# Dynamic expert-mixed convolution with group normalisation and wavelet-domain channel mixing

A Trainium2 kernel in raw Bass, and a series of changes to it. Each change is traced through the code, then its result is given.

For each of 16 images the sync engine loads chunks of the next image and stores finished output, while the tensor engine convolves the current image into PSUM banks 6 and 7, eight rows at a time, with attention-mixed expert weights. The result is kept in `x1` as an fp16 high part and an fp16 remainder; its channel sums and squares give a second group normalisation. Two units of 32 channels then pass through a wavelet transform, two mixing products on the bands and the inverse transform, with the scalar engine writing most high parts and the vector and pool engines the remainders. Working buffers such as `Z`, `R`, `L`, `I` and `O` have two slots each. Handovers between engines are ordered by counting semaphores; in the image loop their expected values are computed from the image, unit and step.

## The inputs

The reference program's inputs, by name, type and shape:

~~~text
x: float32 [16, 64, 112, 112]
L0_conv_conv_w: float32 [4, 64, 64, 3, 3]
L0_conv_att_w1: float32 [16, 64]
L0_conv_att_w2: float32 [4, 16]
L1_conv_w1: float32 [2, 4, 16, 16]
L1_conv_w2: float32 [2, 4, 16, 16]
L1_conv_b1: float32 [2, 4, 16]
L1_conv_b2: float32 [2, 4, 16]
~~~

## The kernel

This version passes the check below. Parts that the changes do not touch are left out, as marked.

~~~python
import concourse.bass as bass
from concourse import mybir
from contextlib import ExitStack
import numpy as np
B, C, H, W = 16, 64, 112, 112
NEXP = 4
HID = 16
HW = H * W
PC = 32
UNITS = C // PC
HALF = H // 2
GROUP_N = 2 * HW
WP = W + 2
ROWS = 8
NCONV = H // ROWS
TAPS = 9 * C
NS1 = PC // 2
JG = 2
NG = W // (4 * JG)
NB = 3
ZW = NB * H
RW = NB * HALF
EG = 4
NE = PC // EG
CH = 8
NCH = HALF // CH
CK = CH * W
RB = NB * 64
S5 = 5.0
EPS = 1e-5
def _constants():
# ... lines 32 to 38 left out
    def matrix(f):
        n, p = H, (len(f) - 1) // 2
        m = np.zeros((n, n))
        for o in range(n):
            for t, v in enumerate(f):
                k = o + t - p
                k = -1 - k if k < 0 else (2 * n - 1 - k if k >= n else k)
                m[k, o] += v
        return m
    H0, H1, G0, G1 = (matrix(f) for f in (h0, h1, g0, g1))
    P = H0 @ G0
    def split(m):
        hi = m.astype(np.float16)
        return hi, (m - hi.astype(np.float64)).astype(np.float16)
# ... lines 53 to 87 left out
    c["m1s"] = np.tile(c["m1s"], (2, 1)).astype(np.float32)
# ... lines 89 to 95 left out
    c["diag"] = (ch[:, None] == np.arange(C)[None]).astype(np.float32)
    pg = (np.arange(UNITS)[None] * PC + (np.arange(128) % PC)[:, None]) // 2
    c["pick"] = (pg[:, :, None] == np.arange(C // 2)).astype(np.float32).reshape(128, UNITS * C // 2)
    c["half"] = np.full((128, 1), -0.5, np.float32)
    return c, dict(mix=float(h0.sum() * h1.sum()), hh=float(h1.sum() ** 2), low=float((h0.sum() * g0.sum()) ** 2))
CONSTS, SUMS = _constants()
def dynconv_dtcwt_kernel(nc, A, out):
    fp32, fp16 = mybir.dt.float32, mybir.dt.float16
    ALU, ACT, AX = mybir.AluOpType, mybir.ActivationFunctionType, mybir.AxisListType
    ctx = ExitStack()
    with ctx:
        def sb(name, shape, dt):
            return ctx.enter_context(nc.sbuf_tensor(name, shape, dt))
        loads = ("colf", "rowf", "lowf", "icol", "ilh", "ihh", "b2u", "b2v", "m1s", "m2s", "selg", "selc", "diag",
                 "pick", "half", "b1", "b2", "aw1", "aw2", "cw")
        k = {name: sb("k_" + name, list(A[name].shape), A[name].dtype) for name in loads}
        m1w = sb("m1w", [128, UNITS, 2, 2, 128], fp16)
        m2w = sb("m2w", [128, UNITS, 2, 128], fp16)
        b2U = sb("b2U", [64, C // EG, H], fp16)
        ones16 = sb("ones16", [128, 128], fp16)
# ... lines 116 to 118 left out
        xs = sb("xs", [128, H + 2, WP], fp16)
        x1 = sb("x1", [W, 2, H, C], fp16)
        T = sb("T", [H, 2, 2, W, PC], fp16)
        Y2 = sb("Y2", [128, 2, 2, W, PC], fp16)
        Y1 = sb("Y1", [128, 2, W, PC], fp16)
        zt = sb("zt", [128, JG, ZW], fp32)
        Z = sb("Z", [128, 2, 2, JG, ZW], fp16)
        rt = sb("rt", [128, 2 * JG, NB, HALF], fp32)
        R = sb("R", [128, 2, 2, 2 * JG, RB], fp16)
        lt = sb("lt", [H, EG, W], fp32)
        L = sb("L", [H, 2, 2, EG * W], fp16)
        ib = sb("ib", [W, 2 * EG * 2 * H], fp32)
        I = ib[:].bitcast(fp16).rearrange("p (s a c l h) -> p s a c l h", s=2, a=2, c=EG, l=2)
        sq = ib[:, 0:2 * ROWS * C].rearrange("p (s n) -> p s n", s=2)
        acc = ib[:, 2 * ROWS * C:3 * ROWS * C]
        O = sb("O", [H, 2, EG, W], fp32)
        wc = sb("wc", [128, TAPS], fp32)
        w16 = sb("w16", [128, 2, TAPS], fp16)
        bst = sb("bst", [128, 2 * NCH, 6], fp32)
        sm = sb("sm", [128, 32], fp32)
        gst = sb("gst", [128, 8, C // 2], fp32)
        junk = sb("junk", [128, C // 2], fp32)
        rrow = sb("rrow", [128, C], fp32)
        crow = sb("crow", [128, C], fp32)
        scol = sb("scol", [128, UNITS, 4], fp32)
        m0d = sb("m0d", [C, C], fp32)
        hb = k["m2s"][0:HID, :]
        MEAN, EX2, GM, GE2, CM, VAR, RS, POOL, SD = (sm[:, i:i + 1] for i in range(9))
        LOG, MX, NMX, SUM, RSUM, EXPD, AW = (sm[:, 10:14], sm[:, 14:15], sm[:, 15:16], sm[:, 16:17], sm[:, 17:18],
                                             sm[:, 20:24], sm[:, 24:28])
        TM = sm[:, 9:10]
        PS = ctx.enter_context(nc.psum_tensor("PS", [128, 8, 512], fp32))
        names = """consts_in bst_done pads setup_chain chunk_norm chunk_hi chunk_lo
            a_chain moments groups pow0_in pow0 pooled att1 att1_s logits logit_max expd w_ready
            conv_done x1_lo sq_done acc_done sumsq_done m0_diag g_chain pow1_in pow1
            s1_done t_hi t_lo s2_done z_full z_hi z_lo m1_done r_full r_hi r_lo m2_done y_hi y_lo
            low_done l_full l_hi l_lo i1_done i_hi i_lo f_done o_ready""".split()
        S = {n: ctx.enter_context(nc.semaphore(n)) for n in names}
        xc_in = [ctx.enter_context(nc.semaphore(f"xc_in{s}")) for s in range(2)]
        xs_in = [ctx.enter_context(nc.semaphore(f"xs_in{s}")) for s in range(2)]
        o_out = [ctx.enter_context(nc.semaphore(f"o_out{s}")) for s in range(2)]
        block = ctx.enter_context(nc.Block())
        def bands(slot, part):
            return R[:, slot, part, :, :].rearrange("p j (b n) -> p j b n", b=NB)[:, :, :, 0:HALF]
        xin = A["x"].rearrange("b c (f n) -> b f c n", f=2)
        outv = out.rearrange("b c h w -> b h c w")
        A_LINKS, G_LINKS, N_SETUP = 15, 15, UNITS * 9 + (C // EG) * 4
        XS_CHUNKS = (NCH - NCH // 2, NCH // 2)
        def pairs(eng, first, last, body, unroll=2):
            with eng.Fori(0, (last - first) // unroll) as t:
                for o in range(unroll):
                    body(t * unroll + (first + o), o, t)
        @block.sync
        def _(sp):
            def load_chunk(n, q):
                for f in range(2):
                    c0 = (q % NCH) * CK
                    sp.dma_start(xc[64 * f:64 * f + 64, q % 2, :],
                                 xin[bass.ds(n, 1), f, :, c0:c0 + CK].rearrange("a c n -> (a c) n"))\
                      .then_inc(xc_in[q % 2], 16)
            def measure_loads(n, nn, first):
                for q in range(NCH + 1):
                    if q >= 2:
                        sp.wait_ge(S["bst_done"], nn * 2 * NCH + 2 * (q - 1))
                    elif not first:
                        sp.wait_ge(S["chunk_lo"], nn * NCH - 1 + q)
                    load_chunk(n, q)
            def stack_chunk(nn, q):
                sp.wait_ge(S["chunk_lo"], nn * NCH + q + 1)
                for part in range(2):
                    for f in range(2):
                        r0 = 1 + f * HALF + q * CH
                        sp.dma_start(xs[64 * part:64 * part + 64, r0:r0 + CH, :],
                                     xring[64 * f:64 * f + 64, q % 2, part, :, :]).then_inc(xs_in[q % 2], 16)
            def split_loads(n, nn):
                sp.wait_ge(S["bst_done"], (nn + 1) * 2 * NCH)
                load_chunk(n, NCH + 1)
                for q in range(NCH + 2, 2 * NCH):
                    stack_chunk(nn, q - NCH - 2)
                    load_chunk(n, q)
                stack_chunk(nn, NCH - 2)
                stack_chunk(nn, NCH - 1)
            def store(n, u, p):
                def one(e, o, t):
                    sp.wait_ge(S["o_ready"], u * NE + e + 1)
                    sp.dma_start(outv[bass.ds(n, 1), :, bass.ds(e * EG + p * PC, EG), :].rearrange("a h c w -> (a h) c w"),
                                 O[:, o % 2, :, :]).then_inc(o_out[o % 2], 16)
                pairs(sp, 0, NE, one)
            for name in loads:
                sp.dma_start(k[name][:], A[name]).then_inc(S["consts_in"], 16)
            sp.dma_start(zt[:, :, :].rearrange("p a b -> p (a b)")[:, 0:512], A["m1raw"]).then_inc(S["consts_in"], 16)
            sp.dma_start(rt[:, :, :, :].rearrange("p a b c -> p (a b c)")[:, 0:256], A["m2raw"]).then_inc(S["consts_in"], 16)
            sp.wait_ge(S["pads"], 3)
            measure_loads(0, 0, True)
            split_loads(0, 0)
            with sp.Fori(0, B) as b:
                nxt = (b + 1) % B
                measure_loads(nxt, b + 1, False)
                store(b, b * UNITS, 0)
                split_loads(nxt, b + 1)
                store(b, b * UNITS + 1, 1)
            for s in range(2):
                sp.wait_ge(xs_in[s], (B + 1) * 64 * XS_CHUNKS[s])
                sp.wait_ge(o_out[s], B * UNITS * (NE // 2) * 16)
        @block.tensor
        def _(pe):
            mm = nc.tensor.matmul
            HI_LO = ((0, 0), (0, 1), (1, 0))
            def x1_channel(part, ch):
                return x1[:, part, :, bass.ds(ch, 1)].rearrange("p h c -> p (h c)")
            def group_moments(nn):
                pe.wait_ge(S["moments"], nn + 1)
                mm(PS[:, 6, 0:2], k["selg"][:], sm[:, 0:2], start=True, stop=True)
                mm(PS[:, 6, 2:3], k["selc"][:], sm[:, 0:1], start=True, stop=True).then_inc(S["groups"], 1)
            def attention_hidden(nn):
                pe.wait_ge(S["pooled"], nn + 1)
                mm(PS[0:HID, 6, 4:5], k["aw1"][:], POOL[0:C, :], start=True, stop=True).then_inc(S["att1"], 1)
            def attention_logits(nn):
                pe.wait_ge(S["att1_s"], nn + 1)
                mm(PS[:, 6, 8:8 + NEXP], hb, k["aw2"][:], start=True, stop=True).then_inc(S["logits"], 1)
            def channel_sums(kk, first=False, last=False):
                for part in range(2):
                    mm(PS[:, 0, :], ones16[0:W, :], x1[:, part, bass.ds(kk * ROWS, ROWS), :],
                       start=first and part == 0, stop=last and part == 1, skip_group_check=True)
            def conv_bank(kk, slot):
                n, last = 0, 6 * (ROWS + 2) - 1
                for row in range(ROWS + 2):
                    lo, hi = max(row - 2, 0), min(row, ROWS - 1)
                    for dx in range(3):
                        w0 = (dx * 3 + lo - (row - 2)) * C
                        for part in range(2):
                            i = mm(PS[0:W, 6 + slot, lo * C:(hi + 1) * C],
                                   xs[:, bass.ds(kk * ROWS + row, 1), dx:dx + W].rearrange("p a w -> p (a w)"),
                                   w16[:, part, w0:w0 + (hi - lo + 1) * C], start=(n == 0), stop=(n == last),
                                   skip_group_check=True)
                            n += 1
                i.then_inc(S["conv_done"], 1)
            def column_step(u, p, s, slot, reuse):
                if reuse:
                    pe.wait_ge(S["t_hi"], u * NS1 + s - 1)
                    pe.wait_ge(S["t_lo"], u * NS1 + s - 1)
# ... lines 260 to 268 left out
                i.then_inc(S["s1_done"], 1)
            def row_step(u, g, reuse):
                if reuse:
                    pe.wait_ge(S["z_full"], u * NG + g)
                f = k["rowf"]
                for jp in range(JG):
                    st = [[T[:, part, lh, bass.ds(g * (4 * JG) + 4 * jp, 4), :].rearrange("p a c -> p (a c)")
                           for part in range(2)] for lh in range(2)]
                    o = PS[:, jp, :]
# ... lines 278 to 283 left out
                i.then_inc(S["s2_done"], 1)
            def mix1(u, p, g, slot, reuse):
                pe.wait_ge(S["z_hi"], u * NG + g + 1)
                pe.wait_ge(S["z_lo"], u * NG + g + 1)
                if reuse:
                    pe.wait_ge(S["r_full"], u * NG + g)
                n = 0
# ... lines 291 to 297 left out
                i.then_inc(S["m1_done"], 1)
            def mix2(u, p, g, slot, reuse):
                pe.wait_ge(S["r_hi"], u * NG + g + 1)
                pe.wait_ge(S["r_lo"], u * NG + g + 1)
                if reuse:
# ... lines 303 to 312 left out
                i.then_inc(S["m2_done"], 1)
            def low_step(u, p, e, reuse):
                if reuse:
                    pe.wait_ge(S["l_full"], u * NE + e)
                for c in range(EG):
                    for n, (dpart, f) in enumerate(((0, 336), (0, 448), (1, 336))):
                        i = mm(PS[0:H, 4, 112 * c:112 * c + 112], x1_channel(dpart, e * EG + (p * PC + c)),
                               k["colf"][:, f:f + 112], start=(n == 0), stop=(n == 2))
                i.then_inc(S["low_done"], 1)
            def inverse_rows(u, e, reuse):
                if reuse:
                    pe.wait_ge(S["i_hi"], u * NE + e)
                    pe.wait_ge(S["i_lo"], u * NE + e)
                for c in range(EG):
                    a, ch = 224 * (c % 2), e * EG + c
# ... lines 328 to 331 left out
                    for hp in range(2):
                        for dpart, f in HI_LO:
                            i = mm(PS[0:W, c // 2, a + 112:a + 224],
                                   Y2[:, dpart, hp, :, bass.ds(ch, 1)].rearrange("p w c -> p (w c)"),
                                   k["ihh"][:, f * 224 + hp * 112:f * 224 + hp * 112 + 112], start=(n == 0), stop=(n == 5))
                            n += 1
                i.then_inc(S["i1_done"], 1)
            def inverse_cols(u, p, e, slot, reuse):
                pe.wait_ge(S["l_hi"], u * NE + e + 1)
                pe.wait_ge(S["l_lo"], u * NE + e + 1)
                pe.wait_ge(S["i_hi"], u * NE + e + 1)
                pe.wait_ge(S["i_lo"], u * NE + e + 1)
                if reuse:
                    pe.wait_ge(S["o_ready"], u * NE + e)
                o = PS[0:H, 5, 0:EG * W]
                mm(o, b2U[:, bass.ds(e + p * NE, 1), :].rearrange("p a h -> p (a h)"), k["b2v"][:], start=True,
                   stop=False, skip_group_check=True)
                for dpart, f in HI_LO:
# ... lines 350 to 360 left out
            def forward(u, p):
                column_step(u, p, 0, 0, False)
                column_step(u, p, 1, 1, False)
                pairs(pe, 2, NS1, lambda s, o, t: column_step(u, p, s, o, True))
            def mixing(u, p):
                pe.wait_ge(S["t_hi"], (u + 1) * NS1)
# ... lines 367 to 369 left out
                mix1(u, p, 0, 0, False)
                def step(g, o, t):
                    row_step(u, g, True)
                    mix1(u, p, g - 1, (o + 1) % 2, True)
                    mix2(u, p, g - 2, o, True)
# ... lines 375 to 379 left out
                mix2(u, p, 1, 1, True)
                pairs(pe, 4, NG, step)
                mix1(u, p, NG - 1, 1, True)
                mix2(u, p, NG - 2, 0, True)
                mix2(u, p, NG - 1, 1, True)
            def inverse(u, p):
# ... lines 386 to 388 left out
                inverse_rows(u, 0, False)
                def step(e, slot, reuse):
                    low_step(u, p, e + 1, True)
                    inverse_rows(u, e + 1, True)
                    inverse_cols(u, p, e, slot, reuse)
                step(0, 0, False)
                step(1, 1, True)
                pairs(pe, 2, NE - 2, lambda e, o, t: step(e, o, True))
                step(NE - 2, 0, True)
                inverse_cols(u, p, NE - 1, 1, True)
            pe.wait_ge(S["setup_chain"], N_SETUP)
            group_moments(0)
            attention_hidden(0)
            attention_logits(0)
            with pe.Fori(0, B) as b:
                u0, u1 = b * UNITS, b * UNITS + 1
                pe.wait_ge(S["w_ready"], b + 1)
                for s in range(2):
                    pe.wait_ge(xs_in[s], (b + 1) * (64 * XS_CHUNKS[s]))
                conv_bank(0, 0)
                conv_bank(1, 1)
                pe.wait_ge(S["x1_lo"], b * NCONV + 1)
                channel_sums(0, first=True)
                def conv(kk, o, t):
                    conv_bank(kk, o)
                    pe.wait_ge(S["x1_lo"], b * NCONV + kk)
                    channel_sums(kk - 1)
                pairs(pe, 2, NCONV, conv)
                pe.wait_ge(S["x1_lo"], (b + 1) * NCONV)
                channel_sums(NCONV - 1, last=True)
                pe.wait_ge(S["m0_diag"], b + 1)
                mm(PS[:, 5, 0:C], ones32[0:C, :], m0d[:], start=True, stop=True)
                pe.wait_ge(S["acc_done"], (b + 1) * NCONV)
                mm(PS[:, 1, :], ones32[:], acc, start=True, stop=True).then_inc(S["sumsq_done"], 1)
                forward(u0, 0)
                mixing(u0, 0)
                group_moments(b + 1)
                inverse(u0, 0)
                forward(u1, 1)
                attention_hidden(b + 1)
                mixing(u1, 1)
                attention_logits(b + 1)
                inverse(u1, 1)
        @block.scalar
        def _(act):
            copy = nc.scalar.copy
            def conv(b, kk, slot, reuse):
                act.wait_ge(S["conv_done"], b * NCONV + kk + 1)
                copy(x1[:, 0, bass.ds(kk * ROWS, ROWS), :].rearrange("p r c -> p (r c)"), PS[0:W, 6 + slot, :])
                if reuse:
                    act.wait_ge(S["acc_done"], b * NCONV + kk - 1)
                nc.scalar.activation(sq[:, slot, :], PS[0:W, 6 + slot, :], ACT.Square).then_inc(S["sq_done"], 1)
            def t_hi(u, s, o, t):
                act.wait_ge(S["s1_done"], u * NS1 + s + 1)
                copy(T[:, 0, :, :, bass.ds(s * 2, 2)].rearrange("p l w c -> p c (l w)"),
                     PS[0:H, 2 + o, 0:448].rearrange("p (c n) -> p c n", c=2)).then_inc(S["t_hi"], 1)
            def z_full(u, p, g, reuse=True):
                act.wait_ge(S["s2_done"], u * NG + g + 1)
                if reuse:
                    act.wait_ge(S["z_lo"], u * NG + g)
                nc.scalar.activation(zt[:, :, 0:224], PS[:, 0:2, 0:224], ACT.Identity, bias=scol[:, p, 1:2],
                                     scale=scol[:, p, 0:1])
                nc.scalar.activation(zt[:, :, 224:336], PS[:, 0:2, 224:336], ACT.Identity, bias=scol[:, p, 2:3],
                                     scale=scol[:, p, 0:1]).then_inc(S["z_full"], 1)
            def r_full(u, p, g, reuse=True):
                act.wait_ge(S["m1_done"], u * NG + g + 1)
                if reuse:
                    act.wait_ge(S["r_lo"], u * NG + g)
                nc.scalar.activation(rt[:, :, :, :].rearrange("p (j q) b i -> p q j (b i)", j=JG),
                                     PS[:, 2:4, 0:JG * RW].rearrange("p q (j n) -> p q j n", j=JG), ACT.Relu,
                                     bias=k["b1"][:, p:p + 1]).then_inc(S["r_full"], 1)
            def y_hi(u, g):
                act.wait_ge(S["m2_done"], u * NG + g + 1)
                w = bass.ds(g * (4 * JG), 4 * JG)
                copy(Y2[:, 0, :, w, :].rearrange("p q w c -> p q (w c)"),
                     PS[:, 4, :].rearrange("p (q n) -> p q n", q=2))
                copy(Y1[:, 0, w, :].rearrange("p w c -> p (w c)"), PS[:, 7, 0:256]).then_inc(S["y_hi"], 1)
            def l_hi(u, e, slot, reuse):
                act.wait_ge(S["l_full"], u * NE + e + 1)
                if reuse:
                    act.wait_ge(S["f_done"], u * NE + e - 1)
                copy(L[:, slot, 0, :], lt[:, :, :].rearrange("p c w -> p (c w)")).then_inc(S["l_hi"], 1)
            def i_hi(u, e, slot):
                act.wait_ge(S["i1_done"], u * NE + e + 1)
                copy(I[:, slot, 0, :, :, :].rearrange("p (a c) l h -> p a (c l h)", a=2), PS[0:W, 0:2, 0:448])\
                    .then_inc(S["i_hi"], 1)
            def ring_hi(nn, q, slot, xslot, stacked):
                act.wait_ge(S["chunk_norm"], nn * NCH + q + 1)
                if stacked is not None:
                    act.wait_ge(xs_in[slot], (nn * XS_CHUNKS[slot] + stacked) * 64)
                copy(xring[:, slot, 0, :, 1:1 + W], xc[:, xslot, :].rearrange("p (r w) -> p r w", r=CH))\
                    .then_inc(S["chunk_hi"], 1)
            def mixing(u, p, nn):
# ... lines 482 to 484 left out
                if p == 1:
                    ring_hi(nn, 0, 0, 1, None)
                def step(g, o, t):
                    z_full(u, p, g)
                    r_full(u, p, g - 1)
                    y_hi(u, g - 2)
                    if p == 1 and o % 2 == 1:
                        e = o // 2
                        ring_hi(nn, t * 2 + 1 + e, 1 - e, e, t + e)
                pairs(act, 2, NG, step, unroll=4)
                r_full(u, p, NG - 1)
                y_hi(u, NG - 2)
                y_hi(u, NG - 1)
            def inverse(u, p):
                l_hi(u, 0, 0, False)
                i_hi(u, 0, 0)
                l_hi(u, 1, 1, False)
                i_hi(u, 1, 1)
                def step(e, o, t):
                    l_hi(u, e, o, True)
                    i_hi(u, e, o)
                pairs(act, 2, NE, step)
            def expo(nn):
                act.wait_ge(S["logit_max"], nn + 1)
                nc.scalar.activation(EXPD, LOG, ACT.Exp, bias=NMX, accum_out=SUM).then_inc(S["expd"], 1)
# ... lines 510 to 512 left out
            with act.Fori(0, B) as b:
# ... lines 514 to 516 left out
                for p in range(UNITS):
                    u = b * UNITS + p
                    pairs(act, 0, NS1, lambda s, o, t: t_hi(u, s, o, t))
                    if p == 0:
                        act.wait_ge(S["g_chain"], (b + 1) * G_LINKS)
                    mixing(u, p, b + 1)
                    if p == 1:
# ... lines 524 to 526 left out
        def _(dve):
            v = nc.vector
            def tt(o, a, b_, op):
                return v.tensor_tensor(o, a, b_, op)
            def chain(name, per, nn):
                state = [0]
                def link(ins):
                    state[0] += 1
                    ins.then_inc(S[name], 1)
                    dve.wait_ge(S[name], nn * per + state[0])
                return link, state
            def measure(nn, g, slot, half, count):
                if half == 0:
                    dve.wait_ge(xc_in[slot], (nn * NCH + count) * 32)
                v.bn_stats(bst[:, bass.ds(g, 1), :].rearrange("p a n -> p (a n)"),
                           xc[:, slot, half * (CK // 2):(half + 1) * (CK // 2)]).then_inc(S["bst_done"], 1)
            def normalise(nn, slot, count):
                dve.wait_ge(xc_in[slot], (nn * NCH + count) * 32)
                v.tensor_scalar(xc[:, slot, :], xc[:, slot, :], GM, RS, ALU.subtract, ALU.mult)\
                    .then_inc(S["chunk_norm"], 1)
            def part1(nn, link):
                dve.wait_ge(S["bst_done"], (nn + 1) * 2 * NCH)
                link(v.bn_aggr(sm[:, 0:2], bst[:, :, :].rearrange("p a n -> p (a n)")))
                v.scalar_tensor_tensor(EX2, MEAN, MEAN, EX2, ALU.mult, ALU.add).then_inc(S["moments"], 1)
            def part2(nn, link):
                dve.wait_ge(S["groups"], nn + 1)
                link(v.tensor_copy(sm[:, 2:5], PS[:, 6, 0:3]))
                link(v.scalar_tensor_tensor(TM, GM, GM, GE2, ALU.mult, ALU.subtract))
                link(v.tensor_scalar(TM, TM, -1.0, 0.0, ALU.mult, ALU.max))
                v.tensor_scalar_add(VAR, TM, EPS).then_inc(S["pow0_in"], 1)
                dve.wait_ge(S["pow0"], nn + 1)
                link(tt(SD, VAR, RS, ALU.mult))
                v.tensor_scalar(POOL, CM, GM, RS, ALU.subtract, ALU.mult).then_inc(S["pooled"], 1)
            def part4(nn, link):
                dve.wait_ge(S["att1"], nn + 1)
                v.tensor_scalar(hb, PS[0:HID, 6, 4:5].to_broadcast([HID, 128]), 0.0, None, ALU.max)\
                    .then_inc(S["att1_s"], 1)
# ... lines 564 to 579 left out
            def gn1(b):
                link, state = chain("g_chain", G_LINKS, b)
                G = [gst[:, i, :] for i in range(8)]
                dve.wait_ge(S["sumsq_done"], b + 1)
                for i in range(2):
                    link(v.tensor_reduce(G[i], PS[:, i, :].rearrange("p (r g c) -> p g r c", r=ROWS, c=2), AX.XY, ALU.add))
                link(v.tensor_scalar_mul(G[2], G[0], 1.0 / GROUP_N))
                link(tt(G[3], G[2], G[2], ALU.mult))
                link(v.scalar_tensor_tensor(G[4], G[1], 1.0 / GROUP_N, G[3], ALU.mult, ALU.subtract))
                v.tensor_scalar(G[5], G[4], 0.0, EPS, ALU.max, ALU.add).then_inc(S["pow1_in"], 1)
                dve.wait_ge(S["pow1"], b + 1)
                link(tt(G[7], G[2], G[6], ALU.mult))
                link(v.tensor_copy(rrow[:].rearrange("p (g c) -> p g c", c=2),
                                   G[6].unsqueeze(2).to_broadcast([128, C // 2, 2])))
                link(v.tensor_scalar_mul(G[3], G[7], -SUMS["low"]))
                link(tt(crow[:].rearrange("p (g c) -> p g c", c=2), PS[:, 5, 0:C].rearrange("p (g c) -> p g c", c=2),
                        G[3].unsqueeze(2).to_broadcast([128, C // 2, 2]), ALU.add))
                for p in range(UNITS):
                    for i, (src, scale) in enumerate(((G[6], 1.0 / (S5 * S5)), (G[7], -SUMS["mix"]), (G[7], -SUMS["hh"]))):
                        link(v.scalar_tensor_tensor(junk[:], src, scale, k["pick"][:, p * 32:p * 32 + 32], ALU.mult,
                                                    ALU.mult, accum_out=scol[:, p, i:i + 1]))
                dve.nop(nofuse=True)
                return state
            def conv(b, kk, slot):
                dve.wait_ge(S["sq_done"], b * NCONV + kk + 1)
                r = bass.ds(kk * ROWS, ROWS)
                tt(x1[:, 1, r, :].rearrange("p r c -> p (r c)"), PS[0:W, 6 + slot, :],
                   x1[:, 0, r, :].rearrange("p r c -> p (r c)"), ALU.subtract).then_inc(S["x1_lo"], 1)
            def t_lo(u, s, o):
                dve.wait_ge(S["t_hi"], u * NS1 + s + 1)
                hi, lo = (T[:, i, :, :, bass.ds(s * 2, 2)].rearrange("p l w c -> p c (l w)") for i in range(2))
                tt(lo, PS[0:H, 2 + o, 0:448].rearrange("p (c n) -> p c n", c=2), hi, ALU.subtract).then_inc(S["t_lo"], 1)
            def z_hi(u, g, slot, reuse=True):
                dve.wait_ge(S["z_full"], u * NG + g + 1)
                if reuse:
                    dve.wait_ge(S["m1_done"], u * NG + g - 1)
                v.tensor_copy(Z[:, slot, 0, :, :], zt[:, :, :]).then_inc(S["z_hi"], 1)
            def r_hi(u, g, slot, reuse=True):
                dve.wait_ge(S["r_full"], u * NG + g + 1)
                if reuse:
                    dve.wait_ge(S["m2_done"], u * NG + g - 1)
                v.tensor_copy(bands(slot, 0), rt[:, :, :, :]).then_inc(S["r_hi"], 1)
            def y_lo(u, g):
                dve.wait_ge(S["y_hi"], u * NG + g + 1)
                w = bass.ds(g * (4 * JG), 4 * JG)
                hi, lo = (Y2[:, i, :, w, :].rearrange("p q w c -> p q (w c)") for i in range(2))
                tt(lo, PS[:, 4, :].rearrange("p (q n) -> p q n", q=2), hi, ALU.subtract)
                hi, lo = (Y1[:, i, w, :].rearrange("p w c -> p (w c)") for i in range(2))
                tt(lo, PS[:, 7, 0:256], hi, ALU.subtract).then_inc(S["y_lo"], 1)
            def l_full(u, p, e, reuse=True):
                dve.wait_ge(S["low_done"], u * NE + e + 1)
                if reuse:
                    dve.wait_ge(S["l_lo"], u * NE + e)
                tt(lt[:, :, :], PS[0:H, 4, 0:EG * W].rearrange("p (c w) -> p c w", c=EG),
                   rrow[0:H, bass.ds(e * EG + p * PC, EG)].unsqueeze(2).to_broadcast([H, EG, W]), ALU.mult)\
                    .then_inc(S["l_full"], 1)
            def i_lo(u, e, slot):
                dve.wait_ge(S["i_hi"], u * NE + e + 1)
                hi, lo = (I[:, slot, i, :, :, :].rearrange("p (a c) l h -> p a (c l h)", a=2) for i in range(2))
                tt(lo, PS[0:W, 0:2, 0:448], hi, ALU.subtract).then_inc(S["i_lo"], 1)
            def output(u, p, e, slot, used):
                dve.wait_ge(S["f_done"], u * NE + e + 1)
                dve.wait_ge(o_out[slot], (u * (NE // 2) + used) * 16)
                v.scalar_tensor_tensor(O[:, slot, :, :], PS[0:H, 5, 0:EG * W].rearrange("p (c w) -> p c w", c=EG),
                                       1.0 / (S5 * S5), crow[0:H, bass.ds(e * EG + p * PC, EG)].unsqueeze(2)
                                       .to_broadcast([H, EG, W]), ALU.mult, ALU.add).then_inc(S["o_ready"], 1)
            def mixing(u, p, nn):
                z_hi(u, 0, 0, False)
                z_hi(u, 1, 1, False)
                r_hi(u, 0, 0, False)
                if p == 0:
                    measure(nn, 0, 0, 0, 1)
                    measure(nn, 1, 0, 1, 1)
                else:
                    normalise(nn, 1, 4)
                def step(g, o, t):
                    z_hi(u, g, o % 2)
                    r_hi(u, g - 1, (o + 1) % 2, True)
                    y_lo(u, g - 2)
                    e = o // 2
                    if p == 0:
                        measure(nn, g, 1 - e, o % 2, t + 1 + e)
                    elif o % 2 == 0:
                        normalise(nn, e, t + 5)
                pairs(dve, 2, NG, step, unroll=4)
                r_hi(u, NG - 1, 1)
                y_lo(u, NG - 2)
                y_lo(u, NG - 1)
            def inverse(u, p):
                l_full(u, p, 0, False)
                i_lo(u, 0, 0)
                def step(e, slot, used):
                    l_full(u, p, e + 1)
                    i_lo(u, e + 1, 1 - slot)
                    output(u, p, e, slot, used)
                pairs(dve, 0, NE - 2, lambda e, o, t: step(e, o, t))
                step(NE - 2, 0, NE // 2 - 1)
                output(u, p, NE - 1, 1, NE // 2 - 1)
            v.memset(ones16[:], 1.0)
            v.memset(ones32[:], 1.0)
# ... lines 680 to 683 left out
            def slink(ins):
                n_setup[0] += 1
                ins.then_inc(S["setup_chain"], 1)
                dve.wait_ge(S["setup_chain"], n_setup[0])
            dve.wait_ge(S["consts_in"], 16 * (len(loads) + 2))
            raw = zt[:, :, :].rearrange("p a b -> p (a b)")
            raw2 = rt[:, :, :, :].rearrange("p a b c -> p (a b c)")
            for p in range(UNITS):
                for hp in range(2):
                    a = (p * 2 + hp) * 128
# ... lines 694 to 717 left out
            assert state[0] == A_LINKS
            with dve.Fori(0, B) as b:
                link, state = chain("a_chain", A_LINKS, b + 1)
                v.tensor_scalar(m0d[:], k["diag"][0:C, :], GM[0:C, :], None, ALU.mult).then_inc(S["m0_diag"], 1)
                pairs(dve, 0, NCONV, lambda kk, o, t: conv(b, kk, o))
                gs = gn1(b)
                assert gs[0] == G_LINKS
                for p in range(UNITS):
                    u = b * UNITS + p
                    pairs(dve, 0, NS1, lambda s, o, t: t_lo(u, s, o))
                    if p == 1:
                        part4(b + 1, link)
# ... lines 730 to 739 left out
        def _(pool):
            v = nc.gpsimd
            def conv(b, kk, slot, first=False):
                pool.wait_ge(S["sq_done"], b * NCONV + kk + 1)
                if first:
                    v.tensor_copy(acc, sq[:, slot, :]).then_inc(S["acc_done"], 1)
                else:
                    pool.wait_ge(S["acc_done"], b * NCONV + kk)
                    v.tensor_tensor(acc, acc, sq[:, slot, :], ALU.add).then_inc(S["acc_done"], 1)
            def power(done, ready, n, o, a, e):
                pool.wait_ge(S[ready], n + 1)
                v.tensor_tensor(o, a, e, ALU.pow).then_inc(S[done], 1)
            def z_lo(u, g, slot):
                pool.wait_ge(S["z_hi"], u * NG + g + 1)
                v.tensor_tensor(Z[:, slot, 1, :, :], zt[:, :, :], Z[:, slot, 0, :, :], ALU.subtract)\
                    .then_inc(S["z_lo"], 1)
            def r_lo(u, g, slot):
                pool.wait_ge(S["r_hi"], u * NG + g + 1)
                v.tensor_tensor(bands(slot, 1), rt[:, :, :, :], bands(slot, 0), ALU.subtract).then_inc(S["r_lo"], 1)
            def ring_lo(nn, q, slot, xslot):
                pool.wait_ge(S["chunk_hi"], nn * NCH + q + 1)
                v.tensor_tensor(xring[:, slot, 1, :, 1:1 + W], xc[:, xslot, :].rearrange("p (r w) -> p r w", r=CH),
                                xring[:, slot, 0, :, 1:1 + W], ALU.subtract).then_inc(S["chunk_lo"], 1)
            def mixing(u, p, nn):
                z_lo(u, 0, 0)
                z_lo(u, 1, 1)
                r_lo(u, 0, 0)
                if p == 1:
                    ring_lo(nn, 0, 0, 1)
                def step(g, o, t):
                    z_lo(u, g, o % 2)
                    r_lo(u, g - 1, (o + 1) % 2)
                    if p == 1 and o % 2 == 1:
                        e = o // 2
                        ring_lo(nn, t * 2 + 1 + e, 1 - e, e)
                pairs(pool, 2, NG, step, unroll=4)
                r_lo(u, NG - 1, 1)
            def l_lo(u, e, slot):
                pool.wait_ge(S["l_hi"], u * NE + e + 1)
                v.tensor_tensor(L[:, slot, 1, :], lt[:, :, :].rearrange("p c w -> p (c w)"), L[:, slot, 0, :],
                                ALU.subtract).then_inc(S["l_lo"], 1)
            v.memset(xs[:, :, :].rearrange("p r w -> p (r w)"), 0.0).then_inc(S["pads"], 1)
            power("pow0", "pow0_in", 0, RS, VAR, k["half"][:])
            for q in range(NCH):
                ring_lo(0, q, q % 2, (q + 1) % 2)
            with pool.Fori(0, B) as b:
                conv(b, 0, 0, True)
                conv(b, 1, 1)
                pairs(pool, 2, NCONV, lambda kk, o, t: conv(b, kk, o))
                power("pow1", "pow1_in", b, gst[:, 6, :], gst[:, 5, :], k["half"][:].to_broadcast([128, C // 2]))
                for p in range(UNITS):
                    u = b * UNITS + p
                    mixing(u, p, b + 1)
                    pairs(pool, 0, NE, lambda e, o, t: l_lo(u, e, o))
                    if p == 0:
                        power("pow0", "pow0_in", b + 1, RS, VAR, k["half"][:])
def _layout(a):
# ... lines 797 to 815 left out
    d["b1"] = np.stack([np.tile(b1.reshape(2, C)[:, u * PC:(u + 1) * PC].reshape(-1), 2) for u in range(UNITS)], 1)
# ... lines 817 to 819 left out
def kernel(**inputs):
    import concourse.bacc as _bacc
    from concourse.bass_utils import run_bass_kernel_spmd as _run
    nc = _bacc.Bacc("TRN2", target_bir_lowering=False, num_devices=1)
    arrays = _layout({n: np.asarray(v) for n, v in inputs.items()})
    aps = {n: nc.dram_tensor(f"in_{n}", a.shape, mybir.dt.from_np(a.dtype), kind="ExternalInput").ap()
           for n, a in arrays.items()}
    out = nc.dram_tensor("out", (B, C, H, W), mybir.dt.float32, kind="ExternalOutput").ap()
    dynconv_dtcwt_kernel(nc, aps, out)
    r = _run(nc, [{f"in_{n}": a for n, a in arrays.items()}], core_ids=[0])
    return r.results[0]["out"]
~~~

## The check

Each version is built for the chip and then run in the instruction-level simulator with its race detector on. The run must end, and the outputs must be finite and agree with the reference within bounds. A version can fail by a data race (a PSUM bank conflict among them), a semaphore race, a deadlock, NaN or inf, wrong values, a read of memory that it has not written, or a refusal by the build. The simulator fills memory that was never written with NaN and refuses most reads of bytes that still belong to an earlier tile.

## Change 1, to the kernel above

~~~diff
--- before.py
+++ after.py
@@ -164,8 +164,8 @@
         outv = out.rearrange("b c h w -> b h c w")
         A_LINKS, G_LINKS, N_SETUP = 15, 15, UNITS * 9 + (C // EG) * 4
         XS_CHUNKS = (NCH - NCH // 2, NCH // 2)
-        def pairs(eng, first, last, body, unroll=2):
-            with eng.Fori(0, (last - first) // unroll) as t:
+        def pairs(eng, first, last, body, unroll=2, skip=0):
+            with eng.Fori(skip, (last - first) // unroll) as t:
                 for o in range(unroll):
                     body(t * unroll + (first + o), o, t)
         @block.sync
@@ -204,6 +204,8 @@
                     sp.dma_start(outv[bass.ds(n, 1), :, bass.ds(e * EG + p * PC, EG), :].rearrange("a h c w -> (a h) c w"),
                                  O[:, o % 2, :, :]).then_inc(o_out[o % 2], 16)
                 pairs(sp, 0, NE, one)
+            for s in range(2):
+                sp.sem_inc(o_out[s], 16)
             for name in loads:
                 sp.dma_start(k[name][:], A[name]).then_inc(S["consts_in"], 16)
             sp.dma_start(zt[:, :, :].rearrange("p a b -> p (a b)")[:, 0:512], A["m1raw"]).then_inc(S["consts_in"], 16)
@@ -219,7 +221,7 @@
                 store(b, b * UNITS + 1, 1)
             for s in range(2):
                 sp.wait_ge(xs_in[s], (B + 1) * 64 * XS_CHUNKS[s])
-                sp.wait_ge(o_out[s], B * UNITS * (NE // 2) * 16)
+                sp.wait_ge(o_out[s], (B * UNITS * (NE // 2) + 1) * 16)
         @block.tensor
         def _(pe):
             mm = nc.tensor.matmul
@@ -639,7 +641,7 @@
                 tt(lo, PS[0:W, 0:2, 0:448], hi, ALU.subtract).then_inc(S["i_lo"], 1)
             def output(u, p, e, slot, used):
                 dve.wait_ge(S["f_done"], u * NE + e + 1)
-                dve.wait_ge(o_out[slot], (u * (NE // 2) + used) * 16)
+                dve.wait_ge(o_out[slot], (u * (NE // 2) + used + 1) * 16)
                 v.scalar_tensor_tensor(O[:, slot, :, :], PS[0:H, 5, 0:EG * W].rearrange("p (c w) -> p c w", c=EG),
                                        1.0 / (S5 * S5), crow[0:H, bass.ds(e * EG + p * PC, EG)].unsqueeze(2)
                                        .to_broadcast([H, EG, W]), ALU.mult, ALU.add).then_inc(S["o_ready"], 1)
@@ -652,16 +654,18 @@
                     measure(nn, 1, 0, 1, 1)
                 else:
                     normalise(nn, 1, 4)
-                def step(g, o, t):
+                def step(g, o, t, reuse=True):
                     z_hi(u, g, o % 2)
-                    r_hi(u, g - 1, (o + 1) % 2, True)
+                    r_hi(u, g - 1, (o + 1) % 2, reuse)
                     y_lo(u, g - 2)
                     e = o // 2
                     if p == 0:
                         measure(nn, g, 1 - e, o % 2, t + 1 + e)
                     elif o % 2 == 0:
                         normalise(nn, e, t + 5)
-                pairs(dve, 2, NG, step, unroll=4)
+                for o in range(4):
+                    step(2 + o, o, 0, o > 0)
+                pairs(dve, 2, NG, step, unroll=4, skip=1)
                 r_hi(u, NG - 1, 1)
                 y_lo(u, NG - 2)
                 y_lo(u, NG - 1)
~~~

The change raises each `o_out` semaphore by 16 at the start, shifts its waits by 16, and peels the first four vector `mixing` steps, one without `r_hi`'s `m2_done` wait. Two things are to be checked: whether `r_hi` writes slot 1 of `R` only after the previous unit's last `mix2` has read it, and whether each shifted `o_out` wait still stands for the same completed stores.

`NG` is 14, so the wait that `r_hi(u, 1, 1, False)` skips asks `m2_done` for `u * NG + g - 1` = 14u, the count after the previous unit's last `mix2`. That unit's vector `mixing` ended with `y_lo(u, NG - 1)`, which waits for `y_hi` at 14u; the scalar `y_hi` raising it had waited for `m2_done` at 14u. The vector queue is thus already past the last read of slot 1, and unit 0 has no earlier read. The peeled steps cover g = 2 to 5 with `t` = 0, and `skip=1` leaves trips 1 and 2, g = 6 to 13.

`sp.sem_inc(o_out[s], 16)` precedes every store on the sync engine, and a slot gets `NE // 2` = 4 stores of 16 per unit. Reaching `(u * (NE // 2) + used + 1) * 16` therefore takes `u * 4 + used` whole stores. Only one store per slot is in flight, since the next `output` awaits it. The final 2064 equals 16 plus 128 stores of 16.

Verdict: it passes the check.

Result: the version passed the check.

## Change 2, to the kernel above

~~~diff
--- before.py
+++ after.py
@@ -204,6 +204,8 @@
                     sp.dma_start(outv[bass.ds(n, 1), :, bass.ds(e * EG + p * PC, EG), :].rearrange("a h c w -> (a h) c w"),
                                  O[:, o % 2, :, :]).then_inc(o_out[o % 2], 16)
                 pairs(sp, 0, NE, one)
+            for s in range(2):
+                sp.sem_inc(o_out[s], 16)
             for name in loads:
                 sp.dma_start(k[name][:], A[name]).then_inc(S["consts_in"], 16)
             sp.dma_start(zt[:, :, :].rearrange("p a b -> p (a b)")[:, 0:512], A["m1raw"]).then_inc(S["consts_in"], 16)
~~~

The change has the sync engine add 16 to each `o_out` semaphore before the constant loads, and leaves every wait on `o_out` as it was. Two things are to be checked: whether `output` overwrites a slot of `O` only after the store that last read that slot has completed, and whether the final `o_out` waits cover the last store of each slot.

`store` raises `o_out[o % 2]` by 16 when its read of `O[:, o % 2, :, :]` has completed, and `output` waits for `(u * (NE // 2) + used) * 16` before writing the slot. In unit 0, e = 0 writes slot 0 and asks for 0; e = 2 writes slot 0 again with `used` = 1 and asks for 16. `sp.sem_inc(o_out[s], 16)` put the count at 16 before any store was issued, so this wait is met while the e = 0 store may still be reading. The wait on `f_done` only says that the tensor engine has filled the PSUM result. The vector write for e = 2 and the DMA read for e = 0 are unordered, which is a data race on `O`.

The final waits ask for 16 · 2 · 4 · 16 = 2048 per slot. The starting 16 plus 127 stores reach that, so the last store of each slot is uncovered. This second fault lies after all 32 units; the race is met at slot 0's second write in the first.

Verdict: it fails with a data race.

Result: the version failed with a data race.

~~~text
RaceCondition: Single-core race (core 0)
WRITE(O) without proper synchronization with prior op READ(O) that updates o_out0 to 32, but this WRITE only waited on o_out0 >= 0. The prior op is SDMA packets on HWDGE queue of SP (qSPDynamicHW) engines 0,1,2,3,4,5,6,7,8,9,10,11,12,13,14,15 (#94 on engine 0).
Prior Instruction I-282 :  SP DMACopy out=[dt.float32@out_set:R[SP_tmp_280][[112, 112], [12544, 4], [1, 112]], R64[SP_bcreg1_lo:SP_bcreg1_hi]] in=[dt.float32@O_set:[[896, 112], [112, 4], [1, 112]], R64[SP_bcreg1_lo:SP_bcreg1_hi]] queue=qSPDynamicHW mode=Copy oob_is_err=True cce_op=AluOpType.bypass single_packet=False ant_dge_precooked=True  update:S[o_out0]+=16
[cut]
~~~

## Change 3, on top of change 1

~~~diff
--- before.py
+++ after.py
@@ -204,8 +204,6 @@
                     sp.dma_start(outv[bass.ds(n, 1), :, bass.ds(e * EG + p * PC, EG), :].rearrange("a h c w -> (a h) c w"),
                                  O[:, o % 2, :, :]).then_inc(o_out[o % 2], 16)
                 pairs(sp, 0, NE, one)
-            for s in range(2):
-                sp.sem_inc(o_out[s], 16)
             for name in loads:
                 sp.dma_start(k[name][:], A[name]).then_inc(S["consts_in"], 16)
             sp.dma_start(zt[:, :, :].rearrange("p a b -> p (a b)")[:, 0:512], A["m1raw"]).then_inc(S["consts_in"], 16)
~~~

The change removes the two starting `sem_inc` instructions on `o_out` and keeps the waits that count 16 more than the stores before them. Two things are to be checked: whether the final `o_out` waits ask for no more than all the stores add, and whether `o_out` can reach the count that the first `output` of each slot awaits before any store of that slot.

Each slot of `O` is stored `NE // 2` = 4 times per unit, over `B * UNITS` = 32 units. That makes 128 stores of 16, or 2048 counts. The last sync lines wait for `(B * UNITS * (NE // 2) + 1) * 16` = 2064, so they ask for 16 more than all stores add. This wait cannot be met, but it stands behind the whole batch loop and another wait is reached first.

In unit 0 the vector engine comes to `output` with e = 0, slot 0 and `used` = 0, and waits for `o_out[0]` at (0 + 0 + 1) · 16 = 16. The count is 0. The first 16 must come from the e = 0 store, and before issuing it the sync engine waits for `o_ready` at 1. `o_ready` is raised by the instruction of that same `output`, behind its wait. The tensor engine stops too: `inverse_cols` for e = 1 waits for `o_ready` at `u * NE + e` = 1. Vector waits for sync and sync waits for vector, so the kernel deadlocks.

Verdict: it deadlocks.

Result: the version deadlocked.

~~~text
DeadlockException: Deadlock detected!
simulate(): machine quiescent with 41 timeline(s) still parked — deadlock:
  core 0 I-2011: parked on DeviceAcquire { device: Engine { engine: PE, component: WAIT_STAGE }, role: OTHER, parts: DeviceParts { mask: 65535, mode: 0 } }
  core 0 I-2011: parked on SemWait { wait: SyncWait { sync_type: semaphore, id: 150, ant_name: Some("o_ready"), wait_mode: sem_ge_reg, wait_value: None, wait_reg: Some("PE_tmp_1872") }, receive_overhead_ns: 29 }
  core 0 I-2012: parked on DeviceAcquire { device: Engine { engine: PE, component: WAIT_STAGE }, role: OTHER, parts: DeviceParts { mask: 65535, mode: 0 } }
  core 0 I-2013: parked on DeviceAcquire { device: Engine { engine: PE, component: WAIT_STAGE }, role: OTHER, parts: DeviceParts { mask: 65535, mode: 0 } }
[cut]
~~~

## Change 4, to the kernel above

~~~diff
--- before.py
+++ after.py
@@ -150,7 +150,7 @@
         PS = ctx.enter_context(nc.psum_tensor("PS", [128, 8, 512], fp32))
         names = """consts_in bst_done pads setup_chain chunk_norm chunk_hi chunk_lo
             a_chain moments groups pow0_in pow0 pooled att1 att1_s logits logit_max expd w_ready
-            conv_done x1_lo sq_done acc_done sumsq_done m0_diag g_chain pow1_in pow1
+            conv_done x1_hi x1_lo sq_done acc_done sumsq_done m0_diag g_chain pow1_in pow1
             s1_done t_hi t_lo s2_done z_full z_hi z_lo m1_done r_full r_hi r_lo m2_done y_hi y_lo
             low_done l_full l_hi l_lo i1_done i_hi i_lo f_done o_ready""".split()
         S = {n: ctx.enter_context(nc.semaphore(n)) for n in names}
@@ -408,10 +408,12 @@
                 conv_bank(0, 0)
                 conv_bank(1, 1)
                 pe.wait_ge(S["x1_lo"], b * NCONV + 1)
+                pe.wait_ge(S["sq_done"], b * NCONV + 1)
                 channel_sums(0, first=True)
                 def conv(kk, o, t):
                     conv_bank(kk, o)
                     pe.wait_ge(S["x1_lo"], b * NCONV + kk)
+                    pe.wait_ge(S["sq_done"], b * NCONV + kk)
                     channel_sums(kk - 1)
                 pairs(pe, 2, NCONV, conv)
                 pe.wait_ge(S["x1_lo"], (b + 1) * NCONV)
@@ -434,7 +436,8 @@
             copy = nc.scalar.copy
             def conv(b, kk, slot, reuse):
                 act.wait_ge(S["conv_done"], b * NCONV + kk + 1)
-                copy(x1[:, 0, bass.ds(kk * ROWS, ROWS), :].rearrange("p r c -> p (r c)"), PS[0:W, 6 + slot, :])
+                copy(x1[:, 0, bass.ds(kk * ROWS, ROWS), :].rearrange("p r c -> p (r c)"), PS[0:W, 6 + slot, :])\
+                    .then_inc(S["x1_hi"], 1)
                 if reuse:
                     act.wait_ge(S["acc_done"], b * NCONV + kk - 1)
                 nc.scalar.activation(sq[:, slot, :], PS[0:W, 6 + slot, :], ACT.Square).then_inc(S["sq_done"], 1)
~~~

The change adds a semaphore `x1_hi`, raised by the scalar copy into `x1`, and makes the tensor engine wait on `sq_done` before all but the last `channel_sums`. Two things are to be checked: whether each new `sq_done` wait can be met without later tensor-engine work, and whether `x1_hi`, raised but awaited nowhere, leaves the ordering of `x1` and `PS` intact.

`NCONV` is 14. Before `channel_sums(0)` both waits ask for 14b + 1, and in the loop both ask for 14b + `kk`. The vector `conv` raises `x1_lo` only after its own `dve.wait_ge(S["sq_done"], b * NCONV + kk + 1)`, so whenever `x1_lo` has its count, `sq_done` has the same one. The `Square` behind it needs `conv_done` from a `conv_bank` already issued, and at most `acc_done` from the pool sums. No new wait looks forward to later matmuls.

`x1_hi` is a new name, and the diff uses it only for the increment on the copy; 58 semaphores are then held. The copy still precedes `Square` on the scalar queue, a strict FIFO by the Trainium skill's PSUM page, and `Square` still raises `sq_done`. The vector subtraction still awaits that, so it reads `x1[:, 0, r, :]` and the bank after both scalar reads. `conv_bank(kk, o)` rewrites the bank only behind `channel_sums(kk - 2)`, which awaited `x1_lo` for it.

Verdict: it passes the check.

Result: the version passed the check.

## Change 5, on top of change 4

~~~diff
--- before.py
+++ after.py
@@ -408,7 +408,6 @@
                 conv_bank(0, 0)
                 conv_bank(1, 1)
                 pe.wait_ge(S["x1_lo"], b * NCONV + 1)
-                pe.wait_ge(S["sq_done"], b * NCONV + 1)
                 channel_sums(0, first=True)
                 def conv(kk, o, t):
                     conv_bank(kk, o)
@@ -604,7 +603,7 @@
                 dve.nop(nofuse=True)
                 return state
             def conv(b, kk, slot):
-                dve.wait_ge(S["sq_done"], b * NCONV + kk + 1)
+                dve.wait_ge(S["x1_hi"], b * NCONV + kk + 1)
                 r = bass.ds(kk * ROWS, ROWS)
                 tt(x1[:, 1, r, :].rearrange("p r c -> p (r c)"), PS[0:W, 6 + slot, :],
                    x1[:, 0, r, :].rearrange("p r c -> p (r c)"), ALU.subtract).then_inc(S["x1_lo"], 1)
~~~

The change makes the vector `conv` wait on `x1_hi` instead of `sq_done` and drops the tensor engine's `sq_done` wait before `channel_sums(0)`. Two things are to be checked: whether the vector subtraction and the scalar `Square` are kept from accessing one `PS` bank together, and whether the first `Square` has read `PS` bank 6 before the third `conv_bank` rewrites it.

The scalar `conv` reads `PS[0:W, 6 + slot, :]` twice: the copy, which raises `x1_hi`, then `Square`, which raises `sq_done`. The vector `conv` now waits for `x1_hi` at `b * NCONV + kk + 1` and subtracts from the same bank. For `kk` = 0 the copy's completion releases the subtraction just as `Square` follows on the scalar engine, both on bank 6, partitions 0 to 111. Nothing orders these two reads. The Trainium skill's PSUM page says that ScalarE and VectorE reads of one bank and quadrant at the same time collide and mostly return wrong data, so a run on the chip is harmed too. This is a data race on `PS`.

`conv_bank(2, 0)` rewrites bank 6 after `channel_sums(0)`, which now waits only for `x1_lo` at 14b + 1. That count follows the copy and the subtraction, not `Square`, so the first `Square` may still be reading: a second fault. It is met later, because `conv_bank(2, 0)` needs the `x1_lo` of the subtraction that has already collided.

Verdict: it fails with a data race.

Result: the version failed with a data race.

~~~text
PsumBankConflict: PSUM bank conflict (core 0): DVE READ(PS) and the earlier Activation READ(PS) both use PSUM bank 6, partitions 0-31, and nothing orders them: the earlier instruction is Activation instruction #10 and engine DVE is only synchronized with Activation instructions through #9. Two engines may not access one 2048-byte PSUM bank within the same 32-partition quadrant at the same time, reads included and whether or not their bytes overlap (here partitions 0-111 on Activation and 0-111 on DVE): the bank is one single-ported RAM per partition and the hardware does not arbitrate. On trn2 the NEFF runs to completion and NRT reports TRAINIUM_NC_ERROR_TYPE_PSUM_COLLISION (NRT_EXEC_COMPLETED_WITH_ERR, code 1004), a colliding read can return corrupted data and a colliding Activation or DVE write is mostly dropped; measured for every pairing of a PE write, an Activation read or write and a DVE read or write in one block, clean across quadrants and across banks. Order the two with a semaphore wait, or put them on different banks. (neuron-cc's scheduler fences such pairs, in a pass concourse does not run; Tile serializes the accesses to each PSUM bank.)
[cut]
~~~
